# Start-up rework of the attention kernel: load order and load semaphores, the two weight folds, and the first image's normalise and softmax schedule

A Trainium2 kernel in raw Bass, reviewed for correctness before it was run.

## The reference

~~~python
import numpy as np
import jax
import jax.numpy as jnp
def _softmax(x, axis=-1):
    return jax.nn.softmax(x, axis=axis)
def _gelu(x):
    return jax.nn.gelu(x, approximate=True)
def _silu(x):
    return jax.nn.silu(x)
def _sigmoid(x):
    return jax.nn.sigmoid(x)
def _layernorm(x, axis=-1, eps=1e-5):
    m = jnp.mean(x, axis=axis, keepdims=True)
    v = jnp.var(x, axis=axis, keepdims=True)
    return (x - m) / jnp.sqrt(v + eps)
def _scatter_add(tgt, idx, src, axis=0):
    return tgt.at[idx].add(src)
def _segment_sum(src, seg, n):
    return jax.ops.segment_sum(src, seg, n)
kernel_name = 'mk_conv_preact_d1_conv_nhwc256_868303'
def setup_inputs(seed: int = 0):
    np.random.seed(seed)
    _w = jnp.asarray
    def _rec_inputs():
        import jax
        import jax.numpy as jnp
        _gk = jax.random.key(seed)
        x = 7.22e-05 + 1 * jax.random.normal(jax.random.fold_in(_gk, 1), (32, 32, 32, 256), jnp.float32)
        return x
    x = _rec_inputs()
    def _L0_conv_setup():
        import jax, jax.numpy as jnp
        import numpy as np
        C = 256
        key = jax.random.key(seed)
        ks = jax.random.split(key, 9)
        B, H, W = (32, 32, 32)
        s = C ** (-0.5)
        inputs = jax.random.normal(ks[0], (B, H, W, C), jnp.float32)
        Wq = jax.random.normal(ks[1], (C, C), jnp.float32) * s
        Wk = jax.random.normal(ks[2], (C, C), jnp.float32) * s
        Wv = jax.random.normal(ks[3], (C, C), jnp.float32) * s
        Wo = jax.random.normal(ks[4], (C, C), jnp.float32) * s
        bq = jnp.zeros((C,), jnp.float32)
        bk = jnp.zeros((C,), jnp.float32)
        bv = jnp.zeros((C,), jnp.float32)
        bo = jnp.zeros((C,), jnp.float32)
        return {'inputs': inputs, 'Wq': Wq, 'bq': bq, 'Wk': Wk, 'bk': bk, 'Wv': Wv, 'bv': bv, 'Wo': Wo, 'bo': bo}
    _L0_conv_all = _L0_conv_setup()
    _L0_conv_in = {k: v for k, v in _L0_conv_all.items() if k in ('Wq', 'bq', 'Wk', 'bk', 'Wv', 'bv', 'Wo', 'bo', )}
    del _L0_conv_all
    return {
        "x": x,
        "L0_conv_Wq": _L0_conv_in["Wq"],
        "L0_conv_bq": _L0_conv_in["bq"],
        "L0_conv_Wk": _L0_conv_in["Wk"],
        "L0_conv_bk": _L0_conv_in["bk"],
        "L0_conv_Wv": _L0_conv_in["Wv"],
        "L0_conv_bv": _L0_conv_in["bv"],
        "L0_conv_Wo": _L0_conv_in["Wo"],
        "L0_conv_bo": _L0_conv_in["bo"],
    }
def reference(x, L0_conv_Wq, L0_conv_bq, L0_conv_Wk, L0_conv_bk, L0_conv_Wv, L0_conv_bv, L0_conv_Wo, L0_conv_bo):
    import jax
    import jax.numpy as jnp
    def _L0_conv_ref(inputs, Wq, bq, Wk, bk, Wv, bv, Wo, bo):
        import jax, jax.numpy as jnp
        import numpy as np
        C = 256
        B, H, W, c = inputs.shape
        scale = jnp.float32(c) ** (-0.5)
        x = inputs.reshape(B, H * W, c)
        q = x @ Wq + bq
        k = x @ Wk + bk
        v = x @ Wv + bv
        scores = jnp.einsum('bnc,bmc->bnm', q, k) * scale
        attn = jax.nn.softmax(scores, axis=-1)
        attended = jnp.einsum('bnm,bmc->bnc', attn, v)
        out = attended @ Wo + bo
        return out.reshape(B, H, W, c)
    def _gn(v, G=32, eps=1e-5):
        B_, H_, W_, C_ = v.shape
        g = v.reshape(B_, H_, W_, G, C_ // G)
        m = jnp.mean(g, axis=(1, 2, 4), keepdims=True)
        s = jnp.var(g, axis=(1, 2, 4), keepdims=True)
        return ((g - m) / jnp.sqrt(s + eps)).reshape(v.shape)
    def _ln_c(v, eps=1e-6):
        m = jnp.mean(v, axis=-1, keepdims=True)
        s = jnp.var(v, axis=-1, keepdims=True)
        return (v - m) / jnp.sqrt(s + eps)
    def _ln_t(v, eps=1e-5):
        m = jnp.mean(v, axis=-1, keepdims=True)
        s = jnp.var(v, axis=-1, keepdims=True)
        return (v - m) / jnp.sqrt(s + eps)
    def _to_tokens(v):
        B_, H_, W_, C_ = v.shape
        return v.reshape(B_, H_ * W_, C_)
    def _from_tokens(t, like):
        return t.reshape(like.shape)
    x = x + _L0_conv_ref(_gn(x), L0_conv_Wq, L0_conv_bq, L0_conv_Wk, L0_conv_bk, L0_conv_Wv, L0_conv_bv, L0_conv_Wo, L0_conv_bo)
    return x
_drawn_inputs = setup_inputs
def setup_inputs(seed=0):
    import zlib
    import numpy as np
    out = dict(_drawn_inputs(seed))
    spreads = {'L0_conv_bq': (0.0, 0.8),
     'L0_conv_bk': (0.0, 0.8),
     'L0_conv_bv': (0.0, 0.1),
     'L0_conv_bo': (0.0, 0.1)}
    factors = {}
    for name, (base, spread) in spreads.items():
        noise = np.random.default_rng([zlib.crc32(name.encode()), seed]).standard_normal(out[name].shape)
        drawn = base * np.exp(spread * noise) if base else spread * noise
        out[name] = jnp.asarray(drawn.astype(out[name].dtype))
    for name, factor in factors.items():
        out[name] = (out[name] * factor).astype(out[name].dtype)
    return out
~~~

## The kernel before

This version passed the check below.

~~~python
from contextlib import ExitStack
import concourse.bass as bass
from concourse import mybir
F32 = mybir.dt.float32
F32R = mybir.dt.float32r
ALU = mybir.AluOpType
ACT = mybir.ActivationFunctionType
AX_X = mybir.AxisListType.X
P = 128
GROUPS = 32
EPS = 1e-5
def attention_kernel(nc, x, x_turned, wq, bq, wk, bk, wv, bv, wo, bo, out):
    B, H, W, C = x.shape
    N = H * W
    T = N // P
    K = C // P
    CH = 2
    Q = N // CH
    TQ = Q // P
    GC = C // GROUPS
    PIECE = 2
    NP = T // PIECE
    SQ = 32
    NQ = P // SQ
    NG = SQ // GC
    QB = Q // SQ
    SB = 4
    VC = C + 2
    SCALE = float(C) ** -0.5
    x_v = x.rearrange("b h w c -> b (h w) c").rearrange("b (p t) c -> b p t c", t=T)
    out_v = out.rearrange("b h w c -> b (h w) c").rearrange("b (p t) c -> b p t c", t=T)
    with ExitStack() as ctx:
        def sb(name, shape, dt=F32):
            return ctx.enter_context(nc.sbuf_tensor(name, shape, dt))
        def sem(name):
            return ctx.enter_context(nc.semaphore(name))
        def banks(name, n):
            return [ctx.enter_context(nc.psum_tensor(f"{name}{i}", [P, 512], F32)) for i in range(n)]
        ps_s = banks("ps_s", SB)
        ps_o = banks("ps_o", TQ)
        ps_g = [ps_o[0], ps_o[1], ps_s[2], ps_s[3]]
        ps_turn = [ps_o[0], ps_o[1], ps_s[2]]
        ps_a, ps_vo, ps_gb, ps_ob = ps_s[0], ps_s[1], ps_s[3], ps_o[3]
        ident = sb("ident", [P, P])
        ones = sb("ones", [P, P])
        minus_half = sb("minus_half", [P, NG])
        a_hi = sb("a_hi", [P, K, C], F32R)
        a_lo = sb("a_lo", [P, K, C], F32R)
        vo_hi = sb("vo_hi", [P, K, C], F32R)
        vo_lo = sb("vo_lo", [P, K, C], F32R)
        g_bias = sb("g_bias", [P, K])
        out_bias = sb("out_bias", [P, C])
        x_t = sb("x_t", [P, K, N])
        h_hi = sb("h_hi", [P, K, N], F32R)
        h_lo = sb("h_lo", [P, K, N], F32R)
        g_hi = sb("g_hi", [P, K, N], F32R)
        g_lo = sb("g_lo", [P, K, N], F32R)
        v_hi = sb("v_hi", [P, T, VC], F32R)
        v_lo = sb("v_lo", [P, T, C], F32R)
        bn_parts = sb("bn_parts", [P, K, 2, 6])
        chan = sb("chan", [P, 2, SQ])
        chan_turned = sb("chan_turned", [P, 2, SQ])
        mean_sum = sb("mean_sum", [P, NG])
        dev = sb("dev", [P, NG, GC])
        dev2 = sb("dev2", [P, NG, GC])
        spread = sb("spread", [P, NG, GC])
        var_sum = sb("var_sum", [P, NG])
        g_var = sb("g_var", [P, NG])
        group_stats = sb("group_stats", [P, 2, NG])
        norm = sb("norm", [P, 2, SQ])
        s_buf = [sb(f"s_buf{c}", [P, T, Q]) for c in range(CH)]
        p_hi = [sb(f"p_hi{c}", [P, T, Q], F32R) for c in range(CH)]
        p_lo = [sb(f"p_lo{c}", [P, T, Q], F32R) for c in range(CH)]
        top2 = sb("top2", [P, 2, Q])
        top_turned = sb("top_turned", [P, Q])
        part_max = sb("part_max", [P, QB])
        parts = sb("parts", [SQ, NQ, QB])
        query_max = sb("query_max", [P, QB])
        row_max = sb("row_max", [P, Q])
        rden = sb("rden", [P, T])
        o_buf = [sb(f"o_buf{c}", [P, TQ, C]) for c in range(CH)]
        raw = s_buf[1][:, 0:4, :].rearrange("p w (k n) -> p w k n", k=K)
        turned = s_buf[1][:, 4:7, :].rearrange("p w (k n) -> p w k n", k=K)
        tail = s_buf[1][:, 7, :]
        bq_col, bv_col = tail[:, 0:K], tail[:, K:2 * K]
        bo_row = tail[0:1, 8:8 + C]
        bv_wide = o_buf[1][:, 0, 0:K * P].rearrange("p (k n) -> p k n", k=K)
        wqk_in = sem("wqk_in")
        wvo_in = sem("wvo_in")
        const_step = sem("const_step")
        w_turned_ps = sem("w_turned_ps")
        w_turned = sem("w_turned")
        bv_ready = sem("bv_ready")
        fold_ps = sem("fold_ps")
        fold_hi = sem("fold_hi")
        fold_done = sem("fold_done")
        x_copied = [sem(f"x_copied{c}") for c in range(CH)]
        xt_landed = [sem(f"xt_landed{k}") for k in range(K)]
        bn_done = sem("bn_done")
        chan_done = sem("chan_done")
        chan_turned_done = sem("chan_turned_done")
        mean_step = sem("mean_step")
        spread_step = sem("spread_step")
        var_done = sem("var_done")
        rstd_done = sem("rstd_done")
        norm_done = sem("norm_done")
        h_done = sem("h_done")
        h_hi_done = sem("h_hi_done")
        h_lo_done = sem("h_lo_done")
        g_ps = sem("g_ps")
        g_hi_done = sem("g_hi_done")
        g_lo_done = sem("g_lo_done")
        v_ps = sem("v_ps")
        v_hi_done = sem("v_hi_done")
        v_lo_done = sem("v_lo_done")
        s_ps = sem("s_ps")
        s_out = sem("s_out")
        top_step = sem("top_step")
        top_turned_done = sem("top_turned_done")
        part_max_done = sem("part_max_done")
        parts_gathered = sem("parts_gathered")
        query_max_done = sem("query_max_done")
        row_max_done = sem("row_max_done")
        diff_done = sem("diff_done")
        p_hi_done = sem("p_hi_done")
        p_done = sem("p_done")
        p_lo_done = sem("p_lo_done")
        o_ps = sem("o_ps")
        rden_done = sem("rden_done")
        o_out = sem("o_out")
        stored = [sem(f"stored{c}") for c in range(CH)]
        block = ctx.enter_context(nc.Block())
        def after(eng, semaphore, value):
            if not isinstance(value, int) or value > 0:
                eng.wait_ge(semaphore, value)
        def nothing(*_):
            pass
        def images(eng, body):
            body(0, True, False)
            with eng.Fori(1, B - 1) as b:
                body(b, False, False)
            body(B - 1, False, True)
        @block.sync
        def _(sp):
            def load_turned(b):
                after(sp, h_lo_done, b * 2)
                for k in range(K):
                    sp.dma_start(x_t[:, k, :], x_turned[b, k * P:(k + 1) * P, :]).then_inc(xt_landed[k], 16)
            def residual(b, c):
                after(sp, x_copied[c], b * 16)
                sp.dma_start(out_v[b, :, c * TQ:(c + 1) * TQ, :],
                             x_v[b, :, c * TQ:(c + 1) * TQ, :]).then_inc(x_copied[c], 16)
            def load_weight(n, w, landed):
                sp.dma_start(raw[:, n, :, :], w.rearrange("(k p) n -> p k n", p=P)).then_inc(landed, 16)
            load_weight(0, wq, wqk_in)
            load_weight(1, wk, wqk_in)
            with nc.allow_non_contiguous_dma(reason="a short vector, once"):
                sp.dma_start(bq_col, bq.rearrange("(k p) -> p k", p=P)).then_inc(wqk_in, 16)
            load_turned(0)
            load_weight(2, wv, wvo_in)
            load_weight(3, wo, wvo_in)
            with nc.allow_non_contiguous_dma(reason="a short vector, once"):
                sp.dma_start(bv_col, bv.rearrange("(k p) -> p k", p=P)).then_inc(wvo_in, 16)
            sp.dma_start(bo_row, bo.rearrange("(a n) -> a n", a=1)).then_inc(wvo_in, 16)
            residual(0, 0)
            residual(0, 1)
            def body(b, first, last):
                if not last:
                    load_turned(b + 1)
                    residual(b + 1, 0)
                    residual(b + 1, 1)
            images(sp, body)
            after(sp, x_copied[0], 16 * B)
            after(sp, x_copied[1], 16 * B)
            after(sp, stored[0], 16 * B)
            after(sp, stored[1], 16 * B)
        @block.gpsimd
        def _(pool):
            pool.memset(ident[:], 0.0).then_inc(const_step, 1)
            pool.memset(chan[:], 0.0).then_inc(const_step, 1)
            pool.memset(ones[:], 1.0).then_inc(const_step, 1)
            pool.memset(minus_half[:], -0.5).then_inc(const_step, 1)
            pool.memset(v_hi[:, :, C:C + 1].bitcast(F32), 1.0).then_inc(const_step, 1)
            pool.memset(v_hi[:, :, C + 1:VC].bitcast(F32), 0.0).then_inc(const_step, 1)
            pool.wait_ge(const_step, 6)
            pool.affine_select(out=ident[:], in_=ident[:], compare_op=ALU.not_equal, fill=1.0, base=0,
                               pattern=[[-1, P]], channel_multiplier=1).then_inc(const_step, 1)
            def store(b, c):
                after(pool, x_copied[c], b * 16 + 16)
                after(pool, o_out, b * 8 + (4 * c + 4))
                pool.dma_start(out_v[b, :, c * TQ:(c + 1) * TQ, :], o_buf[c][:],
                               accum_op=ALU.add).then_inc(stored[c], 16)
            def inverse_std(b):
                pool.wait_ge(var_done, b + 1)
                pool.tensor_tensor(group_stats[:, 1, :], g_var[:], minus_half[:], ALU.pow).then_inc(rstd_done, 1)
            inverse_std(0)
            def body(b, first, last):
                if not first:
                    store(b - 1, 1)
                if not last:
                    inverse_std(b + 1)
                store(b, 0)
            images(pool, body)
            store(B - 1, 1)
        @block.scalar
        def _(act):
            def h_parts(b):
                after(act, s_ps, b * 16)
                for k in range(K):
                    act.wait_ge(h_done, b * 2 + (k + 1))
                    nc.scalar.activation(h_hi[:, k, :], x_t[:, k, :], ACT.Copy).then_inc(h_hi_done, 1)
            def g_part(b, i):
                act.wait_ge(g_ps, b * 4 + (i + 1))
                c, k = i // 2, i % 2
                nc.scalar.activation(g_hi[:, k, c * Q:(c + 1) * Q], ps_g[i][:], ACT.Identity,
                                     bias=g_bias[:, k:k + 1]).then_inc(g_hi_done, 1)
            def v_part(b, i):
                act.wait_ge(v_ps, b * 4 + (i + 1))
                nc.scalar.activation(v_hi[:, 2 * i:2 * i + 2, 0:C], ps_g[i][:].rearrange("p (t n) -> p t n", t=2),
                                     ACT.Copy).then_inc(v_hi_done, 1)
            def scores_out(b, c, m):
                after(act, p_lo_done, b * 8 + (4 * c + m // PIECE + 1 - 8))
                act.wait_ge(s_ps, b * 16 + (8 * c + m + 1))
                nc.scalar.activation(s_buf[c][:, m, :], ps_s[(8 * c + m) % SB][:], ACT.Copy).then_inc(s_out, 1)
            def exponentials_hi(b, c, i):
                rows = slice(i * PIECE, (i + 1) * PIECE)
                if i == 0:
                    after(act, o_ps, b * 8 + (4 * c + 4 - 8))
                act.wait_ge(diff_done, b * 8 + (4 * c + i + 1))
                nc.scalar.activation(p_hi[c][:, rows, :], s_buf[c][:, rows, :], ACT.Exp,
                                     scale=SCALE).then_inc(p_hi_done, 1)
            def exponentials(b, c, i):
                piece = s_buf[c][:, i * PIECE:(i + 1) * PIECE, :]
                nc.scalar.activation(piece, piece, ACT.Exp, scale=SCALE).then_inc(p_done, 1)
            act.wait_ge(fold_ps, 1)
            nc.scalar.activation(a_hi[:], ps_a[:].rearrange("p (k n) -> p k n", k=K), ACT.Copy).then_inc(fold_hi, 1)
            h_parts(0)
            act.wait_ge(fold_ps, 3)
            nc.scalar.activation(vo_hi[:], ps_vo[:].rearrange("p (k n) -> p k n", k=K), ACT.Copy).then_inc(fold_hi, 1)
            act.wait_ge(fold_done, 2)
            for i in range(4):
                g_part(0, i)
            def softmax_beside(b, c, project):
                for i in range(NP - 1):
                    exponentials_hi(b, c, i)
                    if i == 1:
                        project(2)
                    exponentials(b, c, i)
                    if i == 0:
                        project(0)
                        project(1)
                    elif i == 1:
                        project(3)
            def last_exponentials(b, c):
                exponentials_hi(b, c, NP - 1)
                exponentials(b, c, NP - 1)
            def body(b, first, last):
                scores_out(b, 0, 0)
                if not first:
                    last_exponentials(b - 1, 1)
                for m in range(1, T):
                    scores_out(b, 0, m)
                if first:
                    for i in range(4):
                        v_part(b, i)
                softmax_beside(b, 0, nothing if first else (lambda i: v_part(b, i)))
                scores_out(b, 1, 0)
                last_exponentials(b, 0)
                for m in range(1, T):
                    scores_out(b, 1, m)
                if not last:
                    h_parts(b + 1)
                softmax_beside(b, 1, nothing if last else (lambda i: g_part(b + 1, i)))
            images(act, body)
            last_exponentials(B - 1, 1)
        @block.vector
        def _(dve):
            def channel_stats(b):
                for i in range(4):
                    h, k = i // 2, i % 2
                    if h == 0:
                        dve.wait_ge(xt_landed[k], b * 16 + 16)
                    nc.vector.bn_stats(bn_parts[:, k, h, :], x_t[:, k, h * Q:(h + 1) * Q]).then_inc(bn_done, 1)
            def channel_sums(b):
                for k in range(K):
                    nc.vector.bn_aggr(chan[:, :, k], bn_parts[:, k, :, :]).then_inc(chan_done, 1)
            def by_group(buf):
                return buf[:].unsqueeze(2).broadcast_to([P, NG, GC])
            def group_means(b):
                dve.wait_ge(chan_done, b * 2 + 2)
                nc.vector.transpose(chan_turned[:].rearrange("p s c -> p (s c)"),
                                    chan[:].rearrange("p s c -> p (s c)")).then_inc(chan_turned_done, 1)
                dve.wait_ge(chan_turned_done, b + 1)
                nc.vector.tensor_reduce(mean_sum[:], chan_turned[:, 0, :].rearrange("p (g c) -> p g c", c=GC), AX_X,
                                        ALU.add).then_inc(mean_step, 1)
            def group_spread(b):
                dve.wait_ge(mean_step, b * 2 + 1)
                nc.vector.scalar_tensor_tensor(out=dev[:], in0=by_group(mean_sum), scalar=-1.0 / GC,
                                               in1=chan_turned[:, 0, :].rearrange("p (g c) -> p g c", c=GC),
                                               op0=ALU.mult, op1=ALU.add).then_inc(spread_step, 1)
                nc.vector.tensor_scalar(group_stats[:, 0, :], mean_sum[:], 1.0 / GC, None,
                                        ALU.mult).then_inc(mean_step, 1)
                dve.wait_ge(spread_step, b * 4 + 1)
                nc.vector.tensor_tensor(dev2[:], dev[:], dev[:], ALU.mult).then_inc(spread_step, 1)
                dve.wait_ge(spread_step, b * 4 + 2)
                nc.vector.tensor_tensor(spread[:], chan_turned[:, 1, :].rearrange("p (g c) -> p g c", c=GC), dev2[:],
                                        ALU.add).then_inc(spread_step, 1)
            def group_variance(b):
                dve.wait_ge(spread_step, b * 4 + 3)
                nc.vector.tensor_reduce(var_sum[:], spread[:], AX_X, ALU.add).then_inc(spread_step, 1)
                dve.wait_ge(spread_step, b * 4 + 4)
                nc.vector.tensor_scalar(g_var[:], var_sum[:], 1.0 / GC, EPS, ALU.mult, ALU.add).then_inc(var_done, 1)
            def turn_back(b):
                dve.wait_ge(mean_step, b * 2 + 2)
                dve.wait_ge(rstd_done, b + 1)
                nc.vector.transpose(norm[:].rearrange("p s (g c) -> p (s g) c", c=GC),
                                    group_stats[:].rearrange("p s g -> p (s g)").unsqueeze(2)
                                    .broadcast_to([P, 2 * NG, GC])).then_inc(norm_done, 1)
            def normalise(b):
                dve.wait_ge(norm_done, b + 1)
                for k in range(K):
                    nc.vector.tensor_scalar(x_t[:, k, :], x_t[:, k, :], norm[:, 0, k:k + 1], norm[:, 1, k:k + 1],
                                            ALU.subtract, ALU.mult).then_inc(h_done, 1)
            def h_rest(b, k):
                dve.wait_ge(h_hi_done, b * 2 + (k + 1))
                nc.vector.tensor_tensor(h_lo[:, k, :], x_t[:, k, :], h_hi[:, k, :].bitcast(F32),
                                        ALU.subtract).then_inc(h_lo_done, 1)
            def g_rest(b, i):
                c, k = i // 2, i % 2
                cols = slice(c * Q, (c + 1) * Q)
                dve.wait_ge(g_hi_done, b * 4 + (i + 1))
                nc.vector.scalar_tensor_tensor(out=g_lo[:, k, cols], in0=ps_g[i][:], scalar=g_bias[:, k:k + 1],
                                               in1=g_hi[:, k, cols].bitcast(F32), op0=ALU.add,
                                               op1=ALU.subtract).then_inc(g_lo_done, 1)
            def v_rest(b, i):
                dve.wait_ge(v_hi_done, b * 4 + (i + 1))
                nc.vector.tensor_tensor(v_lo[:, 2 * i:2 * i + 2, :], ps_g[i][:].rearrange("p (t n) -> p t n", t=2),
                                        v_hi[:, 2 * i:2 * i + 2, 0:C].bitcast(F32), ALU.subtract).then_inc(v_lo_done, 1)
            def maxima(b, c, step):
                s, top = s_buf[c], top2[:, 0, :]
                left, right, to, tiles = ((s[:, 0:2, :], s[:, 2:4, :], top2[:], 4),
                                          (top2[:], s[:, 4:6, :], top2[:], 6),
                                          (top, top2[:, 1, :], top, 6),
                                          (top, s[:, 6, :], top, 7),
                                          (top, s[:, 7, :], top, 8))[step]
                if step:
                    dve.wait_ge(top_step, b * 10 + (5 * c + step))
                dve.wait_ge(s_out, b * 16 + (8 * c + tiles))
                nc.vector.tensor_tensor(to, left, right, ALU.max).then_inc(top_step, 1)
            def part_maxima(b, c):
                dve.wait_ge(top_step, b * 10 + (5 * c + 5))
                nc.vector.transpose(top_turned[:], top2[:, 0, :]).then_inc(top_turned_done, 1)
                dve.wait_ge(top_turned_done, b * 2 + (c + 1))
                nc.vector.tensor_reduce(part_max[:], top_turned[:].rearrange("p (i k) -> p i k", k=SQ), AX_X,
                                        ALU.max).then_inc(part_max_done, 1)
            def query_maxima(b, c):
                dve.wait_ge(part_max_done, b * 2 + (c + 1))
                for a in range(NQ):
                    nc.vector.tensor_copy(parts[:, a, :], part_max[a * SQ:(a + 1) * SQ, :]).then_inc(parts_gathered, 1)
                dve.wait_ge(parts_gathered, (b * 2 + (c + 1)) * NQ)
                for a in range(NQ):
                    nc.vector.tensor_reduce(query_max[a * SQ:(a + 1) * SQ, :], parts[:].rearrange("p a i -> p i a"),
                                            AX_X, ALU.max).then_inc(query_max_done, 1)
            def row_maxima(b, c):
                dve.wait_ge(query_max_done, (b * 2 + (c + 1)) * NQ)
                nc.vector.transpose(row_max[:].rearrange("p (i k) -> p i k", k=SQ),
                                    query_max[:].unsqueeze(2).broadcast_to([P, QB, SQ])).then_inc(row_max_done, 1)
            def difference(b, c, i):
                piece = s_buf[c][:, i * PIECE:(i + 1) * PIECE, :]
                if i == 0:
                    dve.wait_ge(row_max_done, b * 2 + (c + 1))
                nc.vector.tensor_tensor(piece, piece, row_max[:].unsqueeze(1).broadcast_to([P, PIECE, Q]),
                                        ALU.subtract).then_inc(diff_done, 1)
            def p_rest(b, c, i):
                rows = slice(i * PIECE, (i + 1) * PIECE)
                if i == 0:
                    after(dve, o_ps, b * 8 + (4 * c + 4 - 8))
                dve.wait_ge(p_done, b * 8 + (4 * c + i + 1))
                nc.vector.tensor_tensor(p_lo[c][:, rows, :], s_buf[c][:, rows, :], p_hi[c][:, rows, :].bitcast(F32),
                                        ALU.subtract).then_inc(p_lo_done, 1)
            def finish(b, c, j):
                t = c * TQ + j
                dve.wait_ge(o_ps, b * 8 + (4 * c + j + 1))
                nc.vector.reciprocal(rden[:, t:t + 1], ps_o[j][:, C:C + 1]).then_inc(rden_done, 1)
                if j == 0:
                    dve.wait_ge(fold_done, 4)
                    after(dve, stored[c], b * 16)
                dve.wait_ge(rden_done, b * 8 + (4 * c + j + 1))
                nc.vector.scalar_tensor_tensor(out=o_buf[c][:, j, :], in0=ps_o[j][:, 0:C], scalar=rden[:, t:t + 1],
                                               in1=out_bias[:], op0=ALU.mult, op1=ALU.add).then_inc(o_out, 1)
            def turned_out(n):
                dve.wait_ge(w_turned_ps, n + 1)
                nc.vector.tensor_copy(turned[:, n, :, :],
                                      ps_turn[n][:].rearrange("p (k n) -> p k n", k=K)).then_inc(w_turned, 1)
            def fold_rest(n, hi, lo, ps):
                dve.wait_ge(fold_hi, n + 1)
                nc.vector.tensor_tensor(lo[:], ps[:].rearrange("p (k n) -> p k n", k=K),
                                        hi[:].bitcast(F32), ALU.subtract).then_inc(fold_done, 1)
            turned_out(0)
            turned_out(1)
            channel_stats(0)
            dve.wait_ge(const_step, 7)
            dve.wait_ge(bn_done, 4)
            channel_sums(0)
            fold_rest(0, a_hi, a_lo, ps_a)
            dve.wait_ge(fold_ps, 2)
            nc.vector.tensor_copy(g_bias[:], ps_gb[:, 0:K]).then_inc(fold_done, 1)
            group_means(0)
            group_spread(0)
            group_variance(0)
            turned_out(2)
            dve.wait_ge(wvo_in, 16 * 4)
            dve.wait_ge(const_step, 7)
            for j in range(K):
                nc.vector.tensor_scalar(bv_wide[:, j, :], ones[:], bv_col[:, j:j + 1], None, ALU.mult).then_inc(bv_ready, 1)
            turn_back(0)
            normalise(0)
            for k in range(K):
                h_rest(0, k)
            fold_rest(1, vo_hi, vo_lo, ps_vo)
            dve.wait_ge(fold_ps, 4)
            nc.vector.tensor_copy(out_bias[:], ps_ob[:, 0:C]).then_inc(fold_done, 1)
            for i in range(4):
                g_rest(0, i)
            def softmax_beside(b, c, finish_tile, h_next, project, next_stats, next_sums):
                part_maxima(b, c)
                finish_tile(0)
                query_maxima(b, c)
                finish_tile(1)
                row_maxima(b, c)
                h_next(0)
                h_next(1)
                difference(b, c, 0)
                difference(b, c, 1)
                finish_tile(2)
                difference(b, c, 2)
                next_stats()
                project(0)
                next_sums()
                finish_tile(3)
                project(1)
                p_rest(b, c, 0)
                project(2)
                difference(b, c, 3)
                project(3)
                p_rest(b, c, 1)
                p_rest(b, c, 2)
                p_rest(b, c, 3)
            def body(b, first, last):
                def next_stats():
                    channel_stats(b + 1)
                    dve.wait_ge(bn_done, b * 4 + 8)
                for step in range(5):
                    maxima(b, 0, step)
                if first:
                    next_stats()
                    for i in range(4):
                        v_rest(b, i)
                    channel_sums(b + 1)
                    softmax_beside(b, 0, nothing, nothing, nothing, nothing, nothing)
                elif last:
                    softmax_beside(b, 0, lambda j: finish(b - 1, 1, j), nothing, lambda i: v_rest(b, i),
                                   nothing, nothing)
                else:
                    softmax_beside(b, 0, lambda j: finish(b - 1, 1, j), nothing, lambda i: v_rest(b, i),
                                   next_stats, lambda: channel_sums(b + 1))
                if not last:
                    group_means(b + 1)
                    group_spread(b + 1)
                maxima(b, 1, 0)
                if not last:
                    group_variance(b + 1)
                maxima(b, 1, 1)
                if not last:
                    turn_back(b + 1)
                maxima(b, 1, 2)
                if not last:
                    normalise(b + 1)
                maxima(b, 1, 3)
                maxima(b, 1, 4)
                softmax_beside(b, 1, lambda j: finish(b, 0, j), nothing if last else (lambda k: h_rest(b + 1, k)),
                               nothing if last else (lambda i: g_rest(b + 1, i)), nothing, nothing)
            images(dve, body)
            for j in range(TQ):
                finish(B - 1, 1, j)
        @block.tensor
        def _(pe):
            def product(ps, pairs, sem_done, start=True, stop=True):
                for n, (stationary, moving) in enumerate(pairs):
                    last = nc.tensor.matmul(ps, stationary, moving, start=start and n == 0,
                                            stop=stop and n == len(pairs) - 1)
                if sem_done is not None:
                    last.then_inc(sem_done, 1)
            wq_t, wk_t, wv_t = (turned[:, n, :, :] for n in range(3))
            wo_sb = raw[:, 3, :, :]
            def turn_weight(n):
                for j in range(K):
                    for k in range(K):
                        last = nc.tensor.transpose(ps_turn[n][:, j * C + k * P:j * C + (k + 1) * P],
                                                   raw[:, n, k, j * P:(j + 1) * P], ident[:])
                last.then_inc(w_turned_ps, 1)
            def fold(ps, left_t, right):
                for k in range(K):
                    product(ps[:, k * C:(k + 1) * C],
                            [(left_t[:, j, k * P:(k + 1) * P], right[:, j, :]) for j in range(K)],
                            fold_ps if k == K - 1 else None)
            def project_g(b):
                pe.wait_ge(h_hi_done, b * 2 + 2)
                pe.wait_ge(h_lo_done, b * 2 + 2)
                for i in range(4):
                    c, k = i // 2, i % 2
                    if i < 2:
                        after(pe, o_out, b * 8 + (i + 1 - 8))
                    elif i == 2:
                        after(pe, s_out, b * 16)
                    rows, cols = slice(k * P, (k + 1) * P), slice(c * Q, (c + 1) * Q)
                    product(ps_g[i][:], [(a[:, kk, rows], h[:, kk, cols]) for kk in range(K)
                                             for a, h in ((a_hi, h_hi), (a_hi, h_lo), (a_lo, h_hi))], g_ps)
            def project_v(b):
                for i in range(4):
                    if i < 2:
                        after(pe, o_out, b * 8 + (i + 1 - 4))
                    elif i == 2:
                        pe.wait_ge(s_out, b * 16 + 8)
                    for tt in range(2):
                        cols = slice((2 * i + tt) * P, (2 * i + tt + 1) * P)
                        product(ps_g[i][:, tt * C:(tt + 1) * C],
                                [(h[:, kk, cols], w[:, kk, :]) for kk in range(K)
                                 for h, w in ((h_hi, vo_hi), (h_hi, vo_lo), (h_lo, vo_hi))],
                                v_ps if tt == 1 else None)
            def scores(b, c, m):
                if m == 0:
                    pe.wait_ge(g_lo_done, b * 4 + (2 * c + 2))
                if m in (2, 3):
                    pe.wait_ge(v_lo_done if c else g_lo_done, b * 4 + (m + 1))
                after(pe, s_out, b * 16 + (8 * c + m + 1 - SB))
                rows, cols = slice(m * P, (m + 1) * P), slice(c * Q, (c + 1) * Q)
                product(ps_s[(8 * c + m) % SB][:], [(h[:, kk, rows], g[:, kk, cols]) for kk in range(K)
                                                    for h, g in ((h_hi, g_hi), (h_hi, g_lo), (h_lo, g_hi))], s_ps)
            def attend(b, c, j):
                if j == 0:
                    pe.wait_ge(v_lo_done, b * 4 + 4)
                if j >= 2:
                    after(pe, o_out, b * 8 + (4 * c + j + 1 - 4))
                ps, cols = ps_o[j], slice(j * P, (j + 1) * P)
                for m in range(T):
                    if j == 0 and m % PIECE == 0:
                        pe.wait_ge(p_lo_done, b * 8 + (4 * c + m // PIECE + 1))
                    nc.tensor.matmul(ps[:, 0:VC], p_hi[c][:, m, cols], v_hi[:, m, :], start=m == 0, stop=False)
                    nc.tensor.matmul(ps[:, 0:C], p_hi[c][:, m, cols], v_lo[:, m, :], start=False, stop=False)
                    last = nc.tensor.matmul(ps[:, 0:VC], p_lo[c][:, m, cols], v_hi[:, m, :], start=False,
                                            stop=m == T - 1)
                last.then_inc(o_ps, 1)
            pe.wait_ge(wqk_in, 16 * 3)
            pe.wait_ge(const_step, 7)
            turn_weight(0)
            turn_weight(1)
            pe.wait_ge(w_turned, 2)
            fold(ps_a, wq_t, wk_t)
            for k in range(K):
                product(ps_gb[:, k:k + 1], [(wk_t[:, j, k * P:(k + 1) * P], bq_col[:, j:j + 1]) for j in range(K)],
                        fold_ps if k == K - 1 else None)
            pe.wait_ge(wvo_in, 16 * 4)
            turn_weight(2)
            pe.wait_ge(w_turned, 3)
            fold(ps_vo, wv_t, wo_sb)
            pe.wait_ge(bv_ready, K)
            product(ps_ob[:, 0:C], [(bv_wide[:, j, :], wo_sb[:, j, :]) for j in range(K)]
                    + [(ones[0:1, :], bo_row)], fold_ps)
            pe.wait_ge(fold_done, 2)
            project_g(0)
            pe.wait_ge(fold_done, 4)
            def body(b, first, last):
                for m in range(T):
                    scores(b, 0, m)
                if not first:
                    for j in range(TQ):
                        attend(b - 1, 1, j)
                project_v(b)
                for m in range(T):
                    scores(b, 1, m)
                for j in range(TQ):
                    attend(b, 0, j)
                if not last:
                    project_g(b + 1)
            images(pe, body)
            for j in range(TQ):
                attend(B - 1, 1, j)
_INS = ['x'] + [f'L0_conv_{n}' for n in ('Wq', 'bq', 'Wk', 'bk', 'Wv', 'bv', 'Wo', 'bo')]
_OUTS = [((32, 32, 32, 256), 'float32')]
def kernel(**inputs):
    import numpy as _np
    import concourse.bacc as _bacc
    from concourse import mybir as _mybir
    from concourse.bass_utils import run_bass_kernel_spmd as _run
    nc = _bacc.Bacc("TRN2", target_bir_lowering=False, num_devices=1)
    arrays, args = {}, []
    for name in _INS:
        a = _np.ascontiguousarray(inputs[name])
        arrays[f"in_{name}_dram"] = a
        args.append(nc.dram_tensor(f"in_{name}_dram", a.shape, _mybir.dt.from_np(a.dtype), kind="ExternalInput").ap())
    for i, (shape, dtype) in enumerate(_OUTS):
        dt = _mybir.dt.from_np(_np.dtype(dtype))
        args.append(nc.dram_tensor(f"out_{i}_dram", shape, dt, kind="ExternalOutput").ap())
    B, H, W, C = arrays["in_x_dram"].shape
    x_turned = arrays["in_x_dram"].reshape(B, P, H * W // P, C).transpose(0, 3, 2, 1).reshape(B, C, H * W)
    arrays["in_x_turned_dram"] = _np.ascontiguousarray(x_turned)
    turned = nc.dram_tensor("in_x_turned_dram", x_turned.shape, _mybir.dt.float32, kind="ExternalInput").ap()
    attention_kernel(nc, args[0], turned, *args[1:])
    r = _run(nc, [arrays], core_ids=[0])
    got = tuple(r.results[0][f"out_{i}_dram"] for i in range(len(_OUTS)))
    return got[0]
~~~

## The change

The change shortens the time before the first scores. The turned input is loaded first, the first image is normalised and split into high and low parts by column halves, and ScalarE rather than VectorE copies the turned weights out of PSUM. The second fold (Wv with Wo, and the output bias) moves behind the first chunk's scores. It gets its own bank `ps_o[2]`, and the second image's statistics run beside the first image's maxima.

~~~diff
--- before.py
+++ after.py
@@ -39,9 +39,9 @@
         ps_s = banks("ps_s", SB)
         ps_o = banks("ps_o", TQ)
         ps_g = [ps_o[0], ps_o[1], ps_s[2], ps_s[3]]
         ps_turn = [ps_o[0], ps_o[1], ps_s[2]]
-        ps_a, ps_vo, ps_gb, ps_ob = ps_s[0], ps_s[1], ps_s[3], ps_o[3]
+        ps_a, ps_vo, ps_gb, ps_ob = ps_s[0], ps_o[2], ps_s[3], ps_o[3]
         ident = sb("ident", [P, P])
         ones = sb("ones", [P, P])
         minus_half = sb("minus_half", [P, NG])
         a_hi = sb("a_hi", [P, K, C], F32R)
@@ -85,8 +85,9 @@
         bq_col, bv_col = tail[:, 0:K], tail[:, K:2 * K]
         bo_row = tail[0:1, 8:8 + C]
         bv_wide = o_buf[1][:, 0, 0:K * P].rearrange("p (k n) -> p k n", k=K)
         wqk_in = sem("wqk_in")
+        bq_in = sem("bq_in")
         wvo_in = sem("wvo_in")
         const_step = sem("const_step")
         w_turned_ps = sem("w_turned_ps")
         w_turned = sem("w_turned")
@@ -103,8 +104,11 @@
         spread_step = sem("spread_step")
         var_done = sem("var_done")
         rstd_done = sem("rstd_done")
         norm_done = sem("norm_done")
+        first_h = sem("first_h")
+        first_h_hi = sem("first_h_hi")
+        first_h_lo = sem("first_h_lo")
         h_done = sem("h_done")
         h_hi_done = sem("h_hi_done")
         h_lo_done = sem("h_lo_done")
         g_ps = sem("g_ps")
@@ -151,16 +155,15 @@
                 sp.dma_start(out_v[b, :, c * TQ:(c + 1) * TQ, :],
                              x_v[b, :, c * TQ:(c + 1) * TQ, :]).then_inc(x_copied[c], 16)
             def load_weight(n, w, landed):
                 sp.dma_start(raw[:, n, :, :], w.rearrange("(k p) n -> p k n", p=P)).then_inc(landed, 16)
+            load_turned(0)
             load_weight(0, wq, wqk_in)
             load_weight(1, wk, wqk_in)
-            with nc.allow_non_contiguous_dma(reason="a short vector, once"):
-                sp.dma_start(bq_col, bq.rearrange("(k p) -> p k", p=P)).then_inc(wqk_in, 16)
-            load_turned(0)
             load_weight(2, wv, wvo_in)
             load_weight(3, wo, wvo_in)
-            with nc.allow_non_contiguous_dma(reason="a short vector, once"):
+            with nc.allow_non_contiguous_dma(reason="two short vectors, once"):
+                sp.dma_start(bq_col, bq.rearrange("(k p) -> p k", p=P)).then_inc(bq_in, 16)
                 sp.dma_start(bv_col, bv.rearrange("(k p) -> p k", p=P)).then_inc(wvo_in, 16)
             sp.dma_start(bo_row, bo.rearrange("(a n) -> a n", a=1)).then_inc(wvo_in, 16)
             residual(0, 0)
             residual(0, 1)
@@ -204,12 +207,16 @@
             store(B - 1, 1)
         @block.scalar
         def _(act):
             def h_parts(b):
-                after(act, s_ps, b * 16)
+                act.wait_ge(s_ps, b * 16)
                 for k in range(K):
                     act.wait_ge(h_done, b * 2 + (k + 1))
                     nc.scalar.activation(h_hi[:, k, :], x_t[:, k, :], ACT.Copy).then_inc(h_hi_done, 1)
+            def first_h_part(k, c, ready, done):
+                act.wait_ge(ready, k + 1)
+                cols = slice(c * Q, (c + 1) * Q)
+                nc.scalar.activation(h_hi[:, k, cols], x_t[:, k, cols], ACT.Copy).then_inc(done, 1)
             def g_part(b, i):
                 act.wait_ge(g_ps, b * 4 + (i + 1))
                 c, k = i // 2, i % 2
                 nc.scalar.activation(g_hi[:, k, c * Q:(c + 1) * Q], ps_g[i][:], ACT.Identity,
@@ -231,13 +238,23 @@
                                      scale=SCALE).then_inc(p_hi_done, 1)
             def exponentials(b, c, i):
                 piece = s_buf[c][:, i * PIECE:(i + 1) * PIECE, :]
                 nc.scalar.activation(piece, piece, ACT.Exp, scale=SCALE).then_inc(p_done, 1)
-            act.wait_ge(fold_ps, 1)
-            nc.scalar.activation(a_hi[:], ps_a[:].rearrange("p (k n) -> p k n", k=K), ACT.Copy).then_inc(fold_hi, 1)
-            h_parts(0)
-            act.wait_ge(fold_ps, 3)
-            nc.scalar.activation(vo_hi[:], ps_vo[:].rearrange("p (k n) -> p k n", k=K), ACT.Copy).then_inc(fold_hi, 1)
+            def turned_out(n):
+                act.wait_ge(w_turned_ps, n + 1)
+                nc.scalar.activation(turned[:, n, :, :], ps_turn[n][:].rearrange("p (k n) -> p k n", k=K),
+                                     ACT.Copy).then_inc(w_turned, 1)
+            def fold_first(hi, ps, value):
+                act.wait_ge(fold_ps, value)
+                nc.scalar.activation(hi[:], ps[:].rearrange("p (k n) -> p k n", k=K), ACT.Copy).then_inc(fold_hi, 1)
+            turned_out(0)
+            turned_out(1)
+            turned_out(2)
+            first_h_part(0, 0, first_h, first_h_hi)
+            first_h_part(1, 0, first_h, first_h_hi)
+            fold_first(a_hi, ps_a, 1)
+            first_h_part(0, 1, h_done, h_hi_done)
+            first_h_part(1, 1, h_done, h_hi_done)
             act.wait_ge(fold_done, 2)
             for i in range(4):
                 g_part(0, i)
             def softmax_beside(b, c, project):
@@ -253,22 +270,39 @@
                         project(3)
             def last_exponentials(b, c):
                 exponentials_hi(b, c, NP - 1)
                 exponentials(b, c, NP - 1)
+            def first_softmax():
+                fold_first(vo_hi, ps_vo, 3)
+                for i in range(4):
+                    v_part(0, i)
+                exponentials_hi(0, 0, 0)
+                scores_out(0, 1, 0)
+                exponentials(0, 0, 0)
+                scores_out(0, 1, 1)
+                exponentials_hi(0, 0, 1)
+                scores_out(0, 1, 2)
+                exponentials(0, 0, 1)
+                scores_out(0, 1, 3)
+                for i in (2, 3):
+                    exponentials_hi(0, 0, i)
+                    exponentials(0, 0, i)
+                for m in range(4, T):
+                    scores_out(0, 1, m)
             def body(b, first, last):
                 scores_out(b, 0, 0)
                 if not first:
                     last_exponentials(b - 1, 1)
                 for m in range(1, T):
                     scores_out(b, 0, m)
                 if first:
-                    for i in range(4):
-                        v_part(b, i)
-                softmax_beside(b, 0, nothing if first else (lambda i: v_part(b, i)))
-                scores_out(b, 1, 0)
-                last_exponentials(b, 0)
-                for m in range(1, T):
-                    scores_out(b, 1, m)
+                    first_softmax()
+                else:
+                    softmax_beside(b, 0, lambda i: v_part(b, i))
+                    scores_out(b, 1, 0)
+                    last_exponentials(b, 0)
+                    for m in range(1, T):
+                        scores_out(b, 1, m)
                 if not last:
                     h_parts(b + 1)
                 softmax_beside(b, 1, nothing if last else (lambda i: g_part(b + 1, i)))
             images(act, body)
@@ -320,8 +354,17 @@
                 dve.wait_ge(norm_done, b + 1)
                 for k in range(K):
                     nc.vector.tensor_scalar(x_t[:, k, :], x_t[:, k, :], norm[:, 0, k:k + 1], norm[:, 1, k:k + 1],
                                             ALU.subtract, ALU.mult).then_inc(h_done, 1)
+            def first_normalise(k, c, done):
+                cols = slice(c * Q, (c + 1) * Q)
+                nc.vector.tensor_scalar(x_t[:, k, cols], x_t[:, k, cols], norm[:, 0, k:k + 1], norm[:, 1, k:k + 1],
+                                        ALU.subtract, ALU.mult).then_inc(done, 1)
+            def first_h_rest(k, c, ready, done):
+                cols = slice(c * Q, (c + 1) * Q)
+                dve.wait_ge(ready, k + 1)
+                nc.vector.tensor_tensor(h_lo[:, k, cols], x_t[:, k, cols], h_hi[:, k, cols].bitcast(F32),
+                                        ALU.subtract).then_inc(done, 1)
             def h_rest(b, k):
                 dve.wait_ge(h_hi_done, b * 2 + (k + 1))
                 nc.vector.tensor_tensor(h_lo[:, k, :], x_t[:, k, :], h_hi[:, k, :].bitcast(F32),
                                         ALU.subtract).then_inc(h_lo_done, 1)
@@ -387,42 +430,68 @@
                     after(dve, stored[c], b * 16)
                 dve.wait_ge(rden_done, b * 8 + (4 * c + j + 1))
                 nc.vector.scalar_tensor_tensor(out=o_buf[c][:, j, :], in0=ps_o[j][:, 0:C], scalar=rden[:, t:t + 1],
                                                in1=out_bias[:], op0=ALU.mult, op1=ALU.add).then_inc(o_out, 1)
-            def turned_out(n):
-                dve.wait_ge(w_turned_ps, n + 1)
-                nc.vector.tensor_copy(turned[:, n, :, :],
-                                      ps_turn[n][:].rearrange("p (k n) -> p k n", k=K)).then_inc(w_turned, 1)
             def fold_rest(n, hi, lo, ps):
                 dve.wait_ge(fold_hi, n + 1)
                 nc.vector.tensor_tensor(lo[:], ps[:].rearrange("p (k n) -> p k n", k=K),
                                         hi[:].bitcast(F32), ALU.subtract).then_inc(fold_done, 1)
-            turned_out(0)
-            turned_out(1)
             channel_stats(0)
             dve.wait_ge(const_step, 7)
             dve.wait_ge(bn_done, 4)
             channel_sums(0)
-            fold_rest(0, a_hi, a_lo, ps_a)
-            dve.wait_ge(fold_ps, 2)
-            nc.vector.tensor_copy(g_bias[:], ps_gb[:, 0:K]).then_inc(fold_done, 1)
             group_means(0)
             group_spread(0)
             group_variance(0)
-            turned_out(2)
+            turn_back(0)
+            dve.wait_ge(norm_done, 1)
+            first_normalise(0, 0, first_h)
+            first_normalise(1, 0, first_h)
+            first_normalise(0, 1, h_done)
+            first_normalise(1, 1, h_done)
+            first_h_rest(0, 0, first_h_hi, first_h_lo)
+            first_h_rest(1, 0, first_h_hi, first_h_lo)
+            fold_rest(0, a_hi, a_lo, ps_a)
+            first_h_rest(0, 1, h_hi_done, h_lo_done)
+            first_h_rest(1, 1, h_hi_done, h_lo_done)
+            dve.wait_ge(fold_ps, 2)
+            nc.vector.tensor_copy(g_bias[:], ps_gb[:, 0:K]).then_inc(fold_done, 1)
+            for i in range(4):
+                g_rest(0, i)
             dve.wait_ge(wvo_in, 16 * 4)
-            dve.wait_ge(const_step, 7)
             for j in range(K):
                 nc.vector.tensor_scalar(bv_wide[:, j, :], ones[:], bv_col[:, j:j + 1], None, ALU.mult).then_inc(bv_ready, 1)
-            turn_back(0)
-            normalise(0)
-            for k in range(K):
-                h_rest(0, k)
-            fold_rest(1, vo_hi, vo_lo, ps_vo)
-            dve.wait_ge(fold_ps, 4)
-            nc.vector.tensor_copy(out_bias[:], ps_ob[:, 0:C]).then_inc(fold_done, 1)
-            for i in range(4):
-                g_rest(0, i)
+            def second_stats():
+                channel_stats(1)
+                dve.wait_ge(bn_done, 8)
+                channel_sums(1)
+                group_means(1)
+                group_spread(1)
+                maxima(0, 0, 0)
+                group_variance(1)
+                maxima(0, 0, 1)
+                turn_back(1)
+                maxima(0, 0, 2)
+                normalise(1)
+                maxima(0, 0, 3)
+                maxima(0, 0, 4)
+            def first_softmax():
+                part_maxima(0, 0)
+                query_maxima(0, 0)
+                row_maxima(0, 0)
+                fold_rest(1, vo_hi, vo_lo, ps_vo)
+                dve.wait_ge(fold_ps, 4)
+                nc.vector.tensor_copy(out_bias[:], ps_ob[:, 0:C]).then_inc(fold_done, 1)
+                difference(0, 0, 0)
+                for i in range(4):
+                    v_rest(0, i)
+                difference(0, 0, 1)
+                p_rest(0, 0, 0)
+                difference(0, 0, 2)
+                p_rest(0, 0, 1)
+                difference(0, 0, 3)
+                p_rest(0, 0, 2)
+                p_rest(0, 0, 3)
             def softmax_beside(b, c, finish_tile, h_next, project, next_stats, next_sums):
                 part_maxima(b, c)
                 finish_tile(0)
                 query_maxima(b, c)
@@ -449,33 +518,31 @@
             def body(b, first, last):
                 def next_stats():
                     channel_stats(b + 1)
                     dve.wait_ge(bn_done, b * 4 + 8)
-                for step in range(5):
-                    maxima(b, 0, step)
                 if first:
-                    next_stats()
-                    for i in range(4):
-                        v_rest(b, i)
-                    channel_sums(b + 1)
-                    softmax_beside(b, 0, nothing, nothing, nothing, nothing, nothing)
-                elif last:
+                    second_stats()
+                    first_softmax()
+                else:
+                    for step in range(5):
+                        maxima(b, 0, step)
+                if last:
                     softmax_beside(b, 0, lambda j: finish(b - 1, 1, j), nothing, lambda i: v_rest(b, i),
                                    nothing, nothing)
-                else:
+                elif not first:
                     softmax_beside(b, 0, lambda j: finish(b - 1, 1, j), nothing, lambda i: v_rest(b, i),
                                    next_stats, lambda: channel_sums(b + 1))
-                if not last:
+                if not first and not last:
                     group_means(b + 1)
                     group_spread(b + 1)
                 maxima(b, 1, 0)
-                if not last:
+                if not first and not last:
                     group_variance(b + 1)
                 maxima(b, 1, 1)
-                if not last:
+                if not first and not last:
                     turn_back(b + 1)
                 maxima(b, 1, 2)
-                if not last:
+                if not first and not last:
                     normalise(b + 1)
                 maxima(b, 1, 3)
                 maxima(b, 1, 4)
                 softmax_beside(b, 1, lambda j: finish(b, 0, j), nothing if last else (lambda k: h_rest(b + 1, k)),
@@ -503,13 +570,20 @@
                 for k in range(K):
                     product(ps[:, k * C:(k + 1) * C],
                             [(left_t[:, j, k * P:(k + 1) * P], right[:, j, :]) for j in range(K)],
                             fold_ps if k == K - 1 else None)
-            def project_g(b):
-                pe.wait_ge(h_hi_done, b * 2 + 2)
-                pe.wait_ge(h_lo_done, b * 2 + 2)
+            def project_g(b, first=False):
+                if first:
+                    pe.wait_ge(first_h_hi, 2)
+                    pe.wait_ge(first_h_lo, 2)
+                else:
+                    pe.wait_ge(h_hi_done, b * 2 + 2)
+                    pe.wait_ge(h_lo_done, b * 2 + 2)
                 for i in range(4):
                     c, k = i // 2, i % 2
+                    if first and i == 2:
+                        pe.wait_ge(h_hi_done, 2)
+                        pe.wait_ge(h_lo_done, 2)
                     if i < 2:
                         after(pe, o_out, b * 8 + (i + 1 - 8))
                     elif i == 2:
                         after(pe, s_out, b * 16)
@@ -550,36 +624,42 @@
                     nc.tensor.matmul(ps[:, 0:C], p_hi[c][:, m, cols], v_lo[:, m, :], start=False, stop=False)
                     last = nc.tensor.matmul(ps[:, 0:VC], p_lo[c][:, m, cols], v_hi[:, m, :], start=False,
                                             stop=m == T - 1)
                 last.then_inc(o_ps, 1)
-            pe.wait_ge(wqk_in, 16 * 3)
+            pe.wait_ge(wqk_in, 16 * 2)
             pe.wait_ge(const_step, 7)
             turn_weight(0)
             turn_weight(1)
+            pe.wait_ge(wvo_in, 16 * 2)
+            turn_weight(2)
             pe.wait_ge(w_turned, 2)
             fold(ps_a, wq_t, wk_t)
+            pe.wait_ge(bq_in, 16)
             for k in range(K):
                 product(ps_gb[:, k:k + 1], [(wk_t[:, j, k * P:(k + 1) * P], bq_col[:, j:j + 1]) for j in range(K)],
                         fold_ps if k == K - 1 else None)
-            pe.wait_ge(wvo_in, 16 * 4)
-            turn_weight(2)
             pe.wait_ge(w_turned, 3)
-            fold(ps_vo, wv_t, wo_sb)
-            pe.wait_ge(bv_ready, K)
-            product(ps_ob[:, 0:C], [(bv_wide[:, j, :], wo_sb[:, j, :]) for j in range(K)]
-                    + [(ones[0:1, :], bo_row)], fold_ps)
             pe.wait_ge(fold_done, 2)
-            project_g(0)
-            pe.wait_ge(fold_done, 4)
+            project_g(0, True)
+            def second_fold():
+                fold(ps_vo, wv_t, wo_sb)
+                pe.wait_ge(bv_ready, K)
+                product(ps_ob[:, 0:C], [(bv_wide[:, j, :], wo_sb[:, j, :]) for j in range(K)]
+                        + [(ones[0:1, :], bo_row)], fold_ps)
+                pe.wait_ge(fold_done, 3)
             def body(b, first, last):
                 for m in range(T):
                     scores(b, 0, m)
-                if not first:
+                if first:
+                    second_fold()
+                else:
                     for j in range(TQ):
                         attend(b - 1, 1, j)
                 project_v(b)
                 for m in range(T):
                     scores(b, 1, m)
+                if first:
+                    pe.wait_ge(fold_done, 4)
                 for j in range(TQ):
                     attend(b, 0, j)
                 if not last:
                     project_g(b + 1)
~~~

## The check

The check is the build for the chip, then a run in the instruction-level simulator with its race detector on. The run must end, and the outputs must be finite and agree with the reference within bounds. The ways it can end:

A. it passes
B. a data race: two accesses to the same memory (SBUF, PSUM or DRAM) that nothing orders, a PSUM bank conflict among them
C. a semaphore race: a wait that different increments can meet, or an increment or clear that is not ordered with a wait and can change what the wait sees
D. deadlock or hang: instructions wait on each other for ever, whether the build finds the cycle, the simulator stops, or the run times out
E. NaN or inf turns up in an output or on the way
F. wrong values: finite, but they differ from the reference by more than the check allows
G. a read of memory that was never written or still holds another tile's data, or an access out of bounds
H. the build refuses the kernel: no space, an operand or instruction that the hardware rules do not allow, or a check of the builder such as low-precision accumulation
I. the chip stops the program with an error

## The review, before the run

**Load semaphores (highest risk).** `wqk_in` now counts only wq and wk. `pe.wait_ge(wqk_in, 16 * 2)` therefore asks for its whole total, and `bq_in` has one DMA and a wait of 16. Both are exact.

`wvo_in` is different. Four DMAs raise it (wv, wo, bv_col, bo_row), for a total of 64, and SP issues all four with no wait between them. The new line before `turn_weight(2)` is `pe.wait_ge(wvo_in, 16 * 2)`. It means "wv and wo have landed", but 32 can come from any mix: bv plus bo, wv plus bo, or parts of all four.

The Trainium skill's page "DMA: Bandwidth & Descriptors" says completion is not FIFO per issuing engine. It also says an intermediate count on a shared semaphore does not tell which bytes have landed.

Two reads of `raw` stand between this wait and `pe.wait_ge(bv_ready, K)`:
- `turn_weight(2)` reads `raw[:, 2]` directly behind it.
- `fold(ps_vo, wv_t, wo_sb)` reads `raw[:, 3]` before `pe.wait_ge(bv_ready, K)`. Only `bv_ready` carries VectorE's full wait of 64. The earlier `g_lo_done` waits do not help, because VectorE waits for 64 after `g_rest(0, 3)`.

The old code waited for `16 * 4` here. Elsewhere the kernel keeps DMA increments ordered or separate: one `xt_landed` per k, one `x_copied` per chunk, and `after(sp, x_copied[c], b * 16)` before each further residual copy. This wait is the only one that breaks that habit.

**Second fold and its overlays.**
- Score writes to `s_buf[1]` cover `raw`, `turned` and `tail`. `scores_out(0, 1, m)` waits for `s_ps` ≥ 9 + m, and PE raises that after `second_fold` and `project_v(0)`. VectorE's read of `bv_col` reaches ACT through `bv_ready` and PE. Safe.
- `bv_wide` lies in `o_buf[1]`. `finish(0, 1, 0)` waits for `fold_done` 4 and for `o_ps`. Safe.

**PSUM banks.**
- `ps_o[2]` (`ps_vo`): ACT and VectorE read it, then `pe.wait_ge(fold_done, 3)`. Safe before `attend(0, 0, 2)`.
- `ps_o[3]` (`ps_ob`): `pe.wait_ge(fold_done, 4)` precedes `attend(0, 0, j)`. Safe.
- `ps_o[0]`, `ps_o[1]` and `ps_s[2]` after the weight turns: `w_turned` 2 and 3 precede `project_g(0, True)`. `ps_s[0]` and `ps_s[3]` are covered by `fold_done` 2.

**First image halves.** `first_h`, `first_h_hi` and `first_h_lo` each reach 2. `h_done`, `h_hi_done` and `h_lo_done` also reach 2 for image 0, so the later waits of `b * 2 + k + 1` still fit. `load_turned(1)` waits for `h_lo_done` 2, raised after every VectorE read of `x_t`; ACT's reads come before through `first_h_hi` and `h_hi_done`. `project_g` waits for the second half at `i == 2`.

**Deadlock, traced in order.**
- PE stops at `fold_done` 2. VectorE gets there through `first_h_rest`, `fold_hi` 1 and `fold_ps` 2, none of which needs PE past that point.
- In `first_softmax`, ACT raises `fold_hi` 2 and does the four `v_part` calls before it waits for `diff_done` 1. VectorE does `difference(0, 0, 0)` before `v_rest`.
- `scores(0, 1, 2)` and `(0, 1, 3)` need `v_lo_done` 3 and 4. `scores(0, 1, 4)` needs `s_out` 9. Each is raised by work that can proceed.
- Pool's `inverse_std(1)` precedes `store(0, 0)`, so `turn_back(1)` is served.

**Counts over image 0.** `bn_done` 8, `top_step` 10, `diff_done` 8, `p_lo_done` 8, `s_out` 16 and `v_lo_done` 4 agree with the loop's formulas for b = 1. The last `diff_done` and `p_lo_done` steps finish as before.

**Same-engine reads.** `g_rest` reads `g_bias` after `g_hi_done`, which follows `fold_done` 2. `first_h_rest` reads `x_t` after a round trip through ACT. Both are ordered.

**Numerics, shapes and build.** The arithmetic is unchanged, the column slices are in bounds, and no tile is added.

The place that deserves the least trust is `pe.wait_ge(wvo_in, 16 * 2)`. A detector that compares memory accesses might report it as a race on `raw`. The direct description is a wait that different increments can satisfy.

Chances: A 13%, B 9%, C 70%, D 3%, E 1%, F 2%, G 1%, H 1%, I 0%.

Forecast: C

## The result

The version failed with a semaphore race.

~~~text
SemaphoreRace: PE (I-1248) waits for semaphore $102 wvo_in >= 32, which can be met by SP (I-56) (incremented it to 16), SP (I-57) (incremented it to 32) and also by SP (I-59) (incremented it to 48), SP (I-60) (incremented it to 64): on hardware the wait may pass after either.
~~~

## The repair

A later version passed the same check. Against the failing version:

~~~diff
--- before.py
+++ after.py
@@ -87,6 +87,7 @@
         bv_wide = o_buf[1][:, 0, 0:K * P].rearrange("p (k n) -> p k n", k=K)
         wqk_in = sem("wqk_in")
         bq_in = sem("bq_in")
+        bias_in = sem("bias_in")
         wvo_in = sem("wvo_in")
         const_step = sem("const_step")
         w_turned_ps = sem("w_turned_ps")
@@ -163,8 +164,8 @@
             load_weight(3, wo, wvo_in)
             with nc.allow_non_contiguous_dma(reason="two short vectors, once"):
                 sp.dma_start(bq_col, bq.rearrange("(k p) -> p k", p=P)).then_inc(bq_in, 16)
-                sp.dma_start(bv_col, bv.rearrange("(k p) -> p k", p=P)).then_inc(wvo_in, 16)
-            sp.dma_start(bo_row, bo.rearrange("(a n) -> a n", a=1)).then_inc(wvo_in, 16)
+                sp.dma_start(bv_col, bv.rearrange("(k p) -> p k", p=P)).then_inc(bias_in, 16)
+            sp.dma_start(bo_row, bo.rearrange("(a n) -> a n", a=1)).then_inc(bias_in, 16)
             residual(0, 0)
             residual(0, 1)
             def body(b, first, last):
@@ -457,7 +458,7 @@
             nc.vector.tensor_copy(g_bias[:], ps_gb[:, 0:K]).then_inc(fold_done, 1)
             for i in range(4):
                 g_rest(0, i)
-            dve.wait_ge(wvo_in, 16 * 4)
+            dve.wait_ge(bias_in, 16 * 2)
             for j in range(K):
                 nc.vector.tensor_scalar(bv_wide[:, j, :], ones[:], bv_col[:, j:j + 1], None, ALU.mult).then_inc(bv_ready, 1)
             def second_stats():
~~~

## Which parts matter

Each of these was run through the same check:

- only the part of the repair at lines 90 to 90 (from `wvo_in = sem("wvo_in")`) of the failing version: failed with a semaphore race, as before
- the repair without its part at lines 166 to 167 (from `sp.dma_start(bv_col, bv.rearrange("(k p) -> p k", p=P)).then_inc(wvo_i`) of the failing version: failed with a semaphore race, as before
- the repair without its part at lines 460 to 460 (from `dve.wait_ge(wvo_in, 16 * 4)`) of the failing version: deadlocked ("DeadlockException: Deadlock detected! / simulate(): machine quiescent with 65 timeline(s) still parked — deadlock: /   core 0 I-121: parked on SemWait { wait: SyncWait { sync_type: semaphore, id: 120, ant_name: Some("var_done"), wait_mode: sem_ge_imm, wait_value: Some(2), wait_reg: None }, receive_overhead_ns: 35 }")

## Why

**The fault.** SP raises `wvo_in` from four DMAs, each by 16 and with no wait between them: `load_weight(2, wv, wvo_in)`, `load_weight(3, wo, wvo_in)`, the load of `bv_col`, and the load of `bo_row`. The total is 64.

Before the change, PE's only wait on `wvo_in` was `16 * 4`. That is the whole total, so it could pass only after all four. VectorE's wait was also `16 * 4`.

The change moved `turn_weight(2)` forward and put `pe.wait_ge(wvo_in, 16 * 2)` in front of it. The line stands for "wv and wo are in", but the semaphore does not carry that meaning. Issue order gives 16 and 32 for the two weights. Completion order is free, so the two bias loads, or a weight and a bias, can also make 32.

**How the message comes about.** In code order SP issues wv, wo, bq, bv, bo. The message names I-56 and I-57 (to 16 and 32) and I-59 and I-60 (to 48 and 64). This fits wv, wo, bv and bo, with the bq load, which raises `bq_in`, as I-58. The tool says that PE's wait for 32 can be met by either pair.

Two reads of `raw` stand between this wait and `pe.wait_ge(bv_ready, K)`. `turn_weight(2)` reads `raw[:, 2]` right behind it. `fold(ps_vo, wv_t, wo_sb)` reads `raw[:, 3]` later, but before `pe.wait_ge(bv_ready, K)`. That wait is the first place where PE inherits VectorE's wait for 64.

**The repair.** It has three parts that work together:
- `bias_in = sem("bias_in")` supplies the second semaphore. Alone it changes nothing: that run failed with the semaphore race as before.
- The bv and bo loads now raise `bias_in`. This part removes the fault, because `wvo_in` then has a total of 32 and only wv and wo can bring it there. The repair without this part still failed with the race.
- `dve.wait_ge(bias_in, 16 * 2)` keeps VectorE's wait reachable and asks for the whole of `bias_in`. The repair without this part deadlocked.

This is a cure. PE's wait now states exactly what its reads need. The reads of the biases stay covered: VectorE reads `bv_col` behind `bias_in` 32. PE reads `bo_row` behind `bv_ready`, which VectorE raises after that same wait.

**The deadlock in the third run.** `dve.wait_ge(wvo_in, 16 * 4)` stands after `g_rest(0, i)` and before the image loop. With bv and bo moved away, `wvo_in` can reach only 32, so VectorE stays there.

Later in VectorE's code, inside `second_stats`, `group_variance(1)` would raise `var_done` to 2. Pool runs `inverse_std(0)`, and then `inverse_std(1)` in the first trip, which waits for `var_done` 2. The printed line shows a wait for that semaphore and value, and only `inverse_std` waits on `var_done`. Pool therefore waits for VectorE, whose own stop lies earlier. The VectorE wait is not in the printed text; it follows from the counts.

**What has nothing to do with it.** The move of the second fold to `ps_o[2]`, the column halves of the first image, the ScalarE copies of the turned weights and the new softmax order are all kept in the version that passed.

**Not settled.** Restoring `16 * 4` on PE's wait would also ask for the full total, at the cost of a later `turn_weight(2)`; not run. In the run without the load lines, nothing raises `bias_in`, so it should also hang if the race were not reported first; that hang was not seen.

## On a chip

It can do harm: the Trainium skill's page "DMA: Bandwidth & Descriptors" says that an intermediate count on a semaphore shared by DMAs in flight does not tell which bytes have landed, and reports stale data read in that way on trn2. Here `turn_weight(2)` could read part of `raw[:, 2]` before wv has landed and give wrong values without an error. No chip run of this kernel is shown, so how often it would happen is open.

## The review in hindsight

The review forecast C and named the line, `pe.wait_ge(wvo_in, 16 * 2)`, which is the wait in the tool's message. The deciding step was to compare each wait with the total of its semaphore. `wqk_in` (32 of 32) and `bq_in` (16 of 16) came out exact, and `wvo_in` came out as 32 of 64 with four unordered DMAs. It also followed both reads of `raw` between the wait and `bv_ready`, and saw that only `bv_ready` brings PE the full count.

One sentence is loose: "Elsewhere the kernel keeps DMA increments ordered or separate". `wqk_in` is also shared by two DMAs with no order between them. It is safe because its wait asks for the whole total, as the review itself had said a few lines earlier.

The doubt whether the report might be a race on `raw` was fair and did not change the forecast. The other places it called safe are kept in the version that passed.

## What to carry to other kernels

When a change lowers a wait to start work earlier, add up everything that raises that semaphore. A wait below the total of several unordered DMAs does not say which of them have landed, whatever order they were issued in. Give the loads that are needed early a semaphore of their own, and wait for its whole total. When increments move to another semaphore, move every wait that counted on them: leaving VectorE's old wait for 64 in place turned the race into a deadlock.
